# A change to a kernel

A Trainium2 kernel in Tile. Each change is traced through the code before it is run; then its result is given, and at the end why.

## The kernel

This version passes the check below. Parts that the changes do not touch are left out, as marked.

~~~python
from contextlib import ExitStack
import numpy as np
import concourse.bass as bass
import concourse.tile as tile
from concourse import mybir
from concourse.bass import ts
from concourse.masks import make_identity
# ... lines 8 to 13 stand in the diff
AX = mybir.AxisListType
# ... lines 15 to 30 stand in the diff
    tc: tile.TileContext,
    x: bass.AP,
    ln_gamma: bass.AP,
    ln_beta: bass.AP,
    Wq: bass.AP,
    bq: bass.AP,
    Wk: bass.AP,
    bk: bass.AP,
    Wv: bass.AP,
    bv: bass.AP,
    Wo: bass.AP,
    bo: bass.AP,
    combine: bass.AP,
    top_idx: bass.AP,
    W1: bass.AP,
    b1: bass.AP,
    W2: bass.AP,
    b2: bass.AP,
    cT: bass.AP,
    wmod: bass.AP,
    rope_cos: bass.AP,
    rope_sin: bass.AP,
    out: bass.AP,
):
    nc = tc.nc
    B, L, D = x.shape
    H = 16
    DH = D // H
    KC = D // P
    NT = L // P
    GH = 4
    NG = H // GH
    W = 32
    QC = 512
    NC = L // QC
    TC = QC // P
    scale = 1.0 / float(np.sqrt(DH))
    const = ctx.enter_context(tc.tile_pool(name="const", bufs=1))
    dram = ctx.enter_context(tc.tile_pool(name="dram", bufs=1, space=bass.MemoryType.DRAM))
    ident = const.tile([P, P], F32, name="ident")
    make_identity(nc, ident)
    eps = const.tile([P, NT], F32, name="eps")
    nc.vector.memset(eps, EPS)
    mhalf = const.tile([P, NT], F32, name="mhalf")
    nc.vector.memset(mhalf, -0.5)
    mod_a = dram.tile([B, 3 * D], F32, name="mod_a")
    mod_b = dram.tile([B, 3 * D], F32, name="mod_b")
    with tc.tile_pool(name="mod", bufs=1) as mp, tc.tile_pool(
        name="mod_ps", bufs=2, space=bass.MemoryType.PSUM
    ) as mps:
        c_sb = mp.tile([P, KC, B], F32, name="c_sb")
        nc.sync.dma_start(out=c_sb, in_=cT.rearrange("(k p) b -> p k b", p=P))
        wm = mp.tile([P, KC, 6 * D], F32, name="wm")
        nc.sync.dma_start(out=wm, in_=wmod.rearrange("(k p) n -> p k n", p=P))
        sg = mp.tile([P, KC, B], F32, name="sg")
        nc.scalar.activation(sg, c_sb, AF.Sigmoid)
        nc.vector.tensor_mul(sg, sg, c_sb)
        mod = mp.tile([B, 6 * D], F32, name="mod")
        for n in range(6 * D // 512):
            ps = mps.tile([B, 512], F32, name="ps")
            for k in range(KC):
                nc.tensor.matmul(
                    ps, lhsT=sg[:, k, :], rhs=wm[:, k, ts(n, 512)], start=(k == 0), stop=(k == KC - 1)
                )
            nc.scalar.copy(mod[:, ts(n, 512)], ps)
        for half, dst in ((0, mod_a), (1, mod_b)):
            o = half * 3 * D
            m3 = mod[:, o : o + 3 * D]
            sc, g = m3[:, D : 2 * D], m3[:, 2 * D : 3 * D]
            nc.vector.tensor_scalar_add(sc, sc, 1.0)
            sign = mp.tile([B, D], F32, name="sign")
            nc.vector.tensor_scalar(sign, g, 0.0, 2.0, ALU.is_ge, ALU.mult)
            nc.vector.tensor_scalar_add(sign, sign, -1.0)
            mag = mp.tile([B, D], F32, name="mag")
            nc.vector.tensor_mul(mag, g, sign)
# ... lines 106 to 145 stand in the diff
        for sign in (1, -1):
            m = wts.tile([P, P], BF16, name=f"mask{sign}", tag=f"mask{sign}")
            nc.gpsimd.memset(m, 0.0)
            nc.gpsimd.affine_select(
                out=m,
                in_=m,
                compare_op=ALU.is_ge,
                fill=NEG,
                base=0,
                pattern=[[-sign, P]],
                channel_multiplier=sign,
# ... lines 157 to 176 stand in the diff
            s["x"] = two.tile([P, NT, D], F32, name=f"x_{b}", tag="x")
            nc.sync.dma_start(out=s["x"], in_=x[b].rearrange("(t p) d -> p t d", p=P))
            s["mod"] = two.tile([P, 3, D], F32, name=f"mod_{b}", tag="mod")
            nc.sync.dma_start(
                out=s["mod"].rearrange("p a d -> p (a d)"),
                in_=mod_a[b, :].partition_broadcast(P),
            )
        def stats(src, name):
            st = wk.tile([P, TC, 6], F32, name=f"st_{name}", tag=f"st_{name}")
            mv = wk.tile([P, TC, 2], F32, name=f"mv_{name}", tag=f"mv_{name}")
            for i in range(TC):
                nc.vector.bn_stats(st[:, i, :], src[:, i, :])
                nc.vector.bn_aggr(mv[:, i, :], st[:, i, :])
            r = wk.tile([P, TC], F32, name=f"rstd_{name}", tag=f"rstd_{name}")
            nc.gpsimd.tensor_tensor(r, mv[:, :, 1], eps[:, :TC], ALU.add)
            nc.gpsimd.tensor_tensor(r, r, mhalf[:, :TC], ALU.pow)
            return mv, r
        def norm(dst, src, mv, rstd):
            for i in range(TC):
                nc.vector.tensor_scalar(
                    dst[:, i, :], src[:, i, :], mv[:, i, 0:1], rstd[:, i : i + 1], ALU.subtract, ALU.mult
                )
        def step_h(b, half):
# ... lines 200 to 378 stand in the diff
                oT = wk.tile([P, QC], F32, name=f"oT_{b}_{G}_{c}", tag="oT")
                nc.scalar.copy(oT, acc[c])
                pt = ps_1.tile([P, TC, P], F32, name=f"po_{b}_{G}_{c}", tag="misc")
                for k in range(TC):
                    nc.tensor.transpose(pt[:, k, :], oT[:, ts(k, P)], ident)
                p4 = pt.rearrange("p t (g c) -> p t g c", c=W)
                rden = wk.tile([P, TC, GH], F32, name=f"rden_{b}_{G}_{c}", tag="rden")
                nc.vector.reciprocal(rden, p4[:, :, :, DH])
                for k in range(TC):
                    nc.vector.tensor_tensor(
                        s["o"][:, c * TC + k, G * GH * DH : (G + 1) * GH * DH].rearrange(
                            "p (g d) -> p g d", d=DH
                        ),
                        p4[:, k, :, 0:DH],
# ... lines 393 to 451 stand in the diff
    NCT = C // P
    N = combine.shape[0]
    shift = L.bit_length() - 1
    assert L == 1 << shift
    idx_pool = ctx.enter_context(tc.tile_pool(name="idx_pool", bufs=1))
    fw = ctx.enter_context(tc.tile_pool(name="fw", bufs=2))
    fk = ctx.enter_context(tc.tile_pool(name="fk", bufs=2))
    fps = ctx.enter_context(tc.tile_pool(name="fps", bufs=2, space=bass.MemoryType.PSUM))
    idx = idx_pool.tile([P, NCT, E], I32, name="idx")
    nc.sync.dma_start(out=idx, in_=top_idx.rearrange("(t p) e -> p t e", p=P))
    bidx = idx_pool.tile([P, NCT, E], I32, name="bidx")
    nc.vector.tensor_single_scalar(bidx, idx, shift, ALU.arith_shift_right)
    widx = idx_pool.tile([P, NCT, E], I32, name="widx")
    nc.vector.tensor_scalar_min(widx, idx, float(N - 1))
    idxf = idx_pool.tile([P, NCT, E], F32, name="idxf")
    nc.vector.tensor_copy(idxf, idx)
    b1_sb = idx_pool.tile([P, E, NF], F32, name="b1_sb")
    nc.sync.dma_start(out=b1_sb, in_=b1)
    def gather(dst, table, index):
        nc.gpsimd.indirect_dma_start(
            out=dst,
            out_offset=None,
            in_=table,
            in_offset=bass.IndirectOffsetOnAxis(ap=index, axis=0),
        )
    xg = idx_pool.tile([P, E, NCT, D], F32, name="xg")
    for e in range(E):
        for t in range(NCT):
            gather(xg[:, e, t, :], out[:, :], idx[:, t, e : e + 1])
    for e in range(E):
        w1_sb = fw.tile([P, KC, FF], F32, name=f"w1_{e}", tag="w1")
        nc.sync.dma_start(out=w1_sb, in_=W1[e].rearrange("(k p) f -> p k f", p=P))
        w2_sb = fw.tile([P, NF, D], F32, name=f"w2_{e}", tag="w2")
        nc.sync.dma_start(out=w2_sb, in_=W2[e].rearrange("(k p) d -> p k d", p=P))
        b2_bc = fw.tile([P, D], F32, name=f"b2_{e}", tag="b2")
        nc.sync.dma_start(out=b2_bc, in_=b2[e].partition_broadcast(P))
        modg = fw.tile([P, NCT, 3 * D], F32, name=f"modg_{e}", tag="modg")
        cw = fw.tile([P, NCT, E], F32, name=f"cw_{e}", tag="cw")
        for t in range(NCT):
            gather(modg[:, t, :], mod_b[:, :], bidx[:, t, e : e + 1])
            gather(cw[:, t, :], combine[:, :], widx[:, t, e : e + 1])
        xe = xg[:, e, :, :]
        mv = fk.tile([P, NCT, 2], F32, name=f"fmv_{e}", tag="fmv")
        for t in range(NCT):
            st = fk.tile([P, 6], F32, name=f"fst_{e}_{t}", tag="fst")
            nc.vector.bn_stats(st, xe[:, t, :])
            nc.vector.bn_aggr(mv[:, t, :], st)
        rstd = fk.tile([P, NCT], F32, name=f"frstd_{e}", tag="frstd")
        nc.gpsimd.tensor_tensor(rstd, mv[:, :, 1], eps[:, :NCT], ALU.add)
        nc.gpsimd.tensor_tensor(rstd, rstd, mhalf[:, :NCT], ALU.pow)
        hn = fk.tile([P, NCT, D], F32, name=f"hn_{e}", tag="hn")
        for t in range(NCT):
            nc.vector.tensor_scalar(
                hn[:, t, :], xe[:, t, :], mv[:, t, 0:1], rstd[:, t : t + 1], ALU.subtract, ALU.mult
            )
        nc.vector.tensor_tensor(hn, hn, modg[:, :, D : 2 * D], ALU.mult)
        nc.vector.tensor_tensor(hn, hn, modg[:, :, 0:D], ALU.add)
        hT = fk.tile([P, KC, C], F32, name=f"hT_{e}", tag="hT")
        for k in range(KC):
            pt = fps.tile([P, NCT, P], F32, name=f"fpt_{e}_{k}", tag="fpt")
            for t in range(NCT):
                nc.tensor.transpose(pt[:, t, :], hn[:, t, ts(k, P)], ident)
            nc.vector.tensor_copy(hT[:, k, :], pt.rearrange("p t q -> p (t q)"))
        gT = fk.tile([P, NF, C], F32, name=f"gT_{e}", tag="gT")
        for f in range(NF):
            ph = fps.tile([P, C], F32, name=f"ph_{e}_{f}", tag="ph")
            for k in range(KC):
                nc.tensor.matmul(
                    ph, lhsT=w1_sb[:, k, ts(f, P)], rhs=hT[:, k, :], start=(k == 0), stop=(k == KC - 1)
                )
            nc.scalar.activation(
                gT[:, f, :], ph, AF.Gelu_apprx_tanh, bias=b1_sb[:, e, f : f + 1]
            )
        for t in range(NCT):
            po = fps.tile([P, D], F32, name=f"fo_{e}_{t}", tag="fo")
            for f in range(NF):
                nc.tensor.matmul(
                    po, lhsT=gT[:, f, ts(t, P)], rhs=w2_sb[:, f, :], start=(f == 0), stop=(f == NF - 1)
                )
            y = fk.tile([P, D], F32, name=f"fy_{e}_{t}", tag="fy")
            nc.vector.tensor_tensor(y, po, b2_bc, ALU.add)
            nc.vector.scalar_tensor_tensor(
                y, y, cw[:, t, e : e + 1], modg[:, t, 2 * D : 3 * D], ALU.mult, ALU.mult
            )
            pi = fps.tile([P, P], F32, name=f"pi_{e}_{t}", tag="fpt")
            nc.tensor.transpose(pi, idxf[:, t, e : e + 1].to_broadcast([P, P]), ident)
            same = fk.tile([P, P], F32, name=f"same_{e}_{t}", tag="same")
            nc.vector.tensor_scalar(same, pi, idxf[:, t, e : e + 1], None, ALU.is_equal)
            psum = fps.tile([P, D], F32, name=f"fs_{e}_{t}", tag="fs")
            nc.tensor.matmul(psum, lhsT=same, rhs=y, start=True, stop=True)
            cur = fk.tile([P, D], F32, name=f"cur_{e}_{t}", tag="cur")
            gather(cur, out[:, :], idx[:, t, e : e + 1])
            nc.vector.tensor_tensor(cur, psum, cur, ALU.add)
# ... lines 545 to 550 left out
def rope_tables(L, d):
# ... lines 552 to 554 left out
    a = (np.arange(L, dtype=np.float32)[:, None] * inv[None, :]).astype(np.float64)
    cos = np.repeat(np.cos(a), 2, axis=1)
    sin = np.stack([-np.sin(a), np.sin(a)], axis=-1).reshape(L, d)
    def tiled(t):
        return np.ascontiguousarray(t.astype(np.float32).reshape(L // P, P, d).transpose(1, 0, 2))
    return tiled(cos), tiled(sin)
def laid_out(inputs):
    a = {k: np.asarray(v) for k, v in inputs.items()}
    _, L, D = a["L0_attn_x"].shape
    E, FF = a["L0_ffn_b1"].shape
    cos, sin = rope_tables(L, 16)
    def by_partition(v):
        return v.reshape(*v.shape[:-1], v.shape[-1] // P, P)
    arrays = [
# ... lines 569 to 571 left out
        *(a[f"L0_attn_{n}"] for n in ("Wq", "bq", "Wk", "bk", "Wv", "bv", "Wo", "bo")),
# ... lines 573 to 580 left out
        cos,
        sin,
    ]
    names = (
        "x ln_gamma ln_beta Wq bq Wk bk Wv bv Wo bo combine top_idx W1 b1 W2 b2 cT wmod rope_cos rope_sin"
    ).split()
    return {f"in_{n}_dram": np.ascontiguousarray(v) for n, v in zip(names, arrays, strict=True)}
def build(arrays):
    import concourse.bacc as bacc
    nc = bacc.Bacc("TRN2", target_bir_lowering=False, num_devices=1)
    args = [
        nc.dram_tensor(n, v.shape, mybir.dt.from_np(v.dtype), kind="ExternalInput").ap()
        for n, v in arrays.items()
    ]
    B, L, D = arrays["in_x_dram"].shape
    args.append(nc.dram_tensor("out_0_dram", (B * L, D), F32, kind="ExternalOutput").ap())
# ... lines 597 to 604 left out
~~~

## The check

Each version is built for the chip and then run in the instruction-level simulator with its race detector on. The run must end, and the outputs must be finite and agree with the reference within bounds. A version can fail by a data race, a semaphore race, a deadlock, NaN or inf, wrong values, a read of memory that it has not written, or a refusal by the build. The simulator fills memory that was never written with NaN and refuses most reads of bytes that still belong to an earlier tile. Tile gives a tile its slot at its first write; tiles of one tag take their slots in the order in which the code first writes them, while other ready work may be reordered; a deadlock over slots is found when the kernel is built.

## Change 1, to the kernel above

~~~diff
--- before.py
+++ after.py
@@ -8,6 +8,7 @@
 from concourse._compat import with_exitstack
 F32 = mybir.dt.float32
 BF16 = mybir.dt.bfloat16
+F32R = mybir.dt.float32r
 I32 = mybir.dt.int32
 AF = mybir.ActivationFunctionType
 ALU = mybir.AluOpType
@@ -15,16 +16,6 @@
 P = 128
 EPS = 1e-5
 NEG = -1e30
-def weave(main, *others):
-    main = list(main)
-    others = [list(o) for o in others]
-    done = [0] * len(others)
-    for n, step in enumerate(main):
-        step()
-        for k, o in enumerate(others):
-            while done[k] < len(o) * (n + 1) // len(main):
-                o[done[k]]()
-                done[k] += 1
 @with_exitstack
 def adaln_block_kernel(
     ctx: ExitStack,
@@ -106,40 +97,76 @@
             nc.vector.tensor_scalar_max(mag, mag, 0.25)
             nc.vector.tensor_mul(g, mag, sign)
             nc.sync.dma_start(out=dst[:, :], in_=m3)
+    KM = 4 * DH + 1
+    KS = KM + 2
+    VW = DH + 1
+    MC = 4
     with ExitStack() as actx:
         wts = actx.enter_context(tc.tile_pool(name="wts", bufs=1))
-        two = actx.enter_context(tc.tile_pool(name="two", bufs=2))
-        wk = actx.enter_context(tc.tile_pool(name="wk", bufs=2))
         ps_s = actx.enter_context(tc.tile_pool(name="ps_s", bufs=3, space=bass.MemoryType.PSUM))
         ps_1 = actx.enter_context(tc.tile_pool(name="ps_1", bufs=1, space=bass.MemoryType.PSUM))
-        wqk_sb = wts.tile([P, KC, 2 * D], F32, name="wqk_sb")
+        wqk = wts.tile([P, KC, 2 * MC, P], F32, name="wqk")
         wv_sb = wts.tile([P, KC, D], F32, name="wv_sb")
         wo_sb = wts.tile([P, KC, D], F32, name="wo_sb")
         for dst, src in (
-            (wqk_sb[:, :, 0:D], Wq),
-            (wqk_sb[:, :, D : 2 * D], Wk),
-            (wv_sb[:, :, :], Wv),
-            (wo_sb[:, :, :], Wo),
+            (wqk[:, :, 0:2, :], Wq),
+            (wqk[:, :, 2:4, :], Wk),
         ):
+            nc.sync.dma_start(out=dst, in_=src.rearrange("(k p) (m n) -> p k m n", p=P, n=P))
+        for dst, src in ((wv_sb, Wv), (wo_sb, Wo)):
             nc.sync.dma_start(out=dst, in_=src.rearrange("(k p) n -> p k n", p=P))
-        bqk_bc = wts.tile([P, 2 * D], F32, name="bqk_bc")
-        bv_bc = wts.tile([P, D], F32, name="bv_bc")
+        for e in range(2):
+            nc.vector.tensor_copy(wqk[:, :, MC:, e::2], wqk[:, :, 0:MC, 1 - e :: 2])
+        brow = wts.tile([2 * MC, P], F32, name="brow")
+        for n, src in enumerate((bq, bk)):
+            nc.sync.dma_start(out=brow[2 * n : 2 * n + 2, :], in_=src.rearrange("(m p) -> m p", p=P))
+            nc.sync.dma_start(
+                out=brow[MC + 2 * n : MC + 2 * n + 2, :], in_=src.rearrange("(m p) -> m p", p=P)
+            )
+        bsw = wts.tile([2 * MC, P], F32, name="bsw")
+        for e in range(2):
+            nc.vector.tensor_copy(bsw[:, e::2], brow[:, 1 - e :: 2])
+        bcol = wts.tile([P, 2, 2 * MC], F32, name="bcol")
         bo_bc = wts.tile([P, D], F32, name="bo_bc")
-        for dst, src in (
-            (bqk_bc[:, 0:D], bq),
-            (bqk_bc[:, D : 2 * D], bk),
-            (bv_bc[:, :], bv),
-            (bo_bc[:, :], bo),
-        ):
-            nc.sync.dma_start(out=dst, in_=src.partition_broadcast(P))
+        nc.sync.dma_start(out=bo_bc, in_=bo.partition_broadcast(P))
+        bvc = wts.tile([P, KC], F32, name="bvc")
+        nc.sync.dma_start(out=bvc, in_=bv.rearrange("(k p) -> p k", p=P))
         gam = wts.tile([P, KC], F32, name="gam")
         nc.sync.dma_start(out=gam, in_=ln_gamma)
         bet = wts.tile([P, KC], F32, name="bet")
         nc.sync.dma_start(out=bet, in_=ln_beta)
-        cos = wts.tile([P, NT, DH], F32, name="cos")
-        nc.sync.dma_start(out=cos, in_=rope_cos)
-        sin = wts.tile([P, NT, DH], F32, name="sin")
-        nc.sync.dma_start(out=sin, in_=rope_sin)
+        cosT = wts.tile([P, L], F32, name="cosT")
+        sinT = wts.tile([P, L], F32, name="sinT")
+        with tc.tile_pool(name="tab", bufs=1) as tb:
+            for dst, src, nm in ((cosT, rope_cos, "cos"), (sinT, rope_sin, "sin")):
+                tab = tb.tile([P, NT, DH], F32, name=f"tab_{nm}", tag=f"tab_{nm}")
+                nc.sync.dma_start(out=tab, in_=src)
+                for c in range(NC):
+                    wide = tb.tile([P, TC, P], F32, name=f"wide_{nm}_{c}", tag="wide")
+                    nc.vector.tensor_copy(
+                        wide.rearrange("p t (h d) -> p t h d", d=DH),
+                        tab[:, ts(c, TC), None, :].to_broadcast([P, TC, P // DH, DH]),
+                    )
+                    pt = ps_1.tile([P, TC, P], F32, name=f"ptab_{nm}_{c}", tag="misc")
+                    for i in range(TC):
+                        nc.tensor.transpose(pt[:, i, :], wide[:, i, :], ident)
+                    nc.scalar.copy(dst[:, ts(c, QC)], pt.rearrange("p t q -> p (t q)"))
+        pb = ps_1.tile([P, 2, 2 * MC], F32, name="pb", tag="misc")
+        for n, src in enumerate((brow, bsw)):
+            nc.tensor.transpose(pb[:, n, :], src, ident[: 2 * MC, : 2 * MC])
+        nc.vector.tensor_copy(bcol, pb)
+        pbo = ps_1.tile([P, D], F32, name="pbo", tag="misc")
+        for k in range(KC):
+            nc.tensor.matmul(
+                pbo,
+                lhsT=bvc[:, k : k + 1].to_broadcast([P, P]),
+                rhs=wo_sb[:, k, :],
+                start=(k == 0),
+                stop=(k == KC - 1),
+            )
+        nc.vector.tensor_tensor(bo_bc, pbo, bo_bc, ALU.add)
+        two = actx.enter_context(tc.tile_pool(name="two", bufs=2))
+        wk = actx.enter_context(tc.tile_pool(name="wk", bufs=2))
         identb = wts.tile([P, P], BF16, name="identb")
         nc.vector.tensor_copy(identb, ident)
         masks = []
@@ -157,20 +184,29 @@
             )
             masks.append(m)
         cmask, cmaskT = masks
-        qk_pads, m_pads, v_pads = [], [], []
+        v_tiles = []
         for n in range(2):
-            t = wts.tile([P, 2 * H, W], F32, name=f"qk_pad{n}", tag=f"qk_pad{n}")
+            t = wts.tile([P, NT, H * VW + W - VW], F32, name=f"v_pad{n}", tag=f"v_pad{n}")
             nc.gpsimd.memset(t, 0.0)
-            nc.vector.memset(t[:, H:, DH : DH + 1], 1.0)
-            qk_pads.append(t)
-        for n in range(2):
-            t = wts.tile([P, NT, GH, W], F32, name=f"m_pad{n}", tag=f"m_pad{n}")
-            nc.gpsimd.memset(t, 0.0)
-            m_pads.append(t)
-            t = wts.tile([P, NT, H, W], F32, name=f"v_pad{n}", tag=f"v_pad{n}")
-            nc.gpsimd.memset(t, 0.0)
-            nc.vector.memset(t[:, :, :, DH : DH + 1], 1.0)
-            v_pads.append(t)
+            nc.vector.memset(
+                t[:, :, 0 : H * VW].rearrange("p t (h c) -> p t h c", c=VW)[:, :, :, DH : DH + 1], 1.0
+            )
+            v_tiles.append(t)
+        RING = 5
+        q_ring, k_ring = [], []
+        for n in range(RING):
+            for ring, nm, value in ((q_ring, "q", 0.0), (k_ring, "k", 1.0)):
+                t = wts.tile([KS, GH, QC], F32R, name=f"{nm}o{n}", tag=f"{nm}o{n}")
+                nc.gpsimd.memset(t[KM - 1 : KS, :, :].bitcast(F32), value)
+                ring.append(t)
+        def at(b, G, half):
+            return ((b * NG + G) * NC + half) % RING
+        parts_d = [
+            dram.tile([2, MC, P, L], F32, name=f"parts{n}", tag=f"parts{n}") for n in range(2)
+        ]
+        max_d = [
+            dram.tile([NC, 2, GH, QC], F32, name=f"max{n}", tag=f"max{n}") for n in range(2)
+        ]
         S = [dict() for _ in range(B)]
         def load(b):
             s = S[b]
@@ -200,179 +236,200 @@
             s = S[b]
             h = wk.tile([P, TC, D], F32, name=f"h_{b}_{half}", tag="h")
             s["h", half] = h
-            mv, rstd = stats(s["x"][:, ts(half, TC), :], "x")
-            norm(h, s["x"][:, ts(half, TC), :], mv, rstd)
+            xh = s["x"][:, ts(half, TC), :]
+            mv, rstd = stats(xh, "x")
+            norm(h, xh, mv, rstd)
             bc = [P, TC, D]
             nc.gpsimd.tensor_tensor(h, h, s["mod"][:, 1:2, :].to_broadcast(bc), ALU.mult)
             nc.gpsimd.tensor_tensor(h, h, s["mod"][:, 0:1, :].to_broadcast(bc), ALU.add)
-        def step_xn(b, half):
+            mv, rstd = stats(h, "h")
+            r = wk.tile([P, TC, D], F32, name=f"r_{b}_{half}", tag="onT", bufs=1)
+            nc.gpsimd.tensor_tensor(r, h, bo_bc[:, None, :].to_broadcast(bc), ALU.add)
+            nc.gpsimd.tensor_tensor(r, r, s["mod"][:, 2:3, :].to_broadcast(bc), ALU.mult)
+            nc.gpsimd.tensor_tensor(xh, xh, r, ALU.add)
+            norm(h, h, mv, rstd)
+        def step_xT(b, half, k):
             s = S[b]
-            h = s["h", half]
-            xnT = wk.tile([P, KC, QC], F32, name=f"xnT_{b}_{half}", tag="xnT", bufs=1)
-            s["xnT"] = xnT
-            mv, rstd = stats(h, "h")
-            xn = wk.tile([P, TC, D], F32, name=f"xn_{b}_{half}", tag="xn", bufs=1)
-            norm(xn, h, mv, rstd)
-            for k in range(KC):
-                pt = ps_1.tile([P, TC, P], F32, name=f"ptx_{b}_{half}_{k}", tag="misc")
-                for i in range(TC):
-                    nc.tensor.transpose(pt[:, i, :], xn[:, i, ts(k, P)], ident)
-                nc.scalar.activation(
-                    xnT[:, k, :],
-                    pt.rearrange("p t q -> p (t q)"),
-                    AF.Identity,
-                    bias=bet[:, k : k + 1],
-                    scale=gam[:, k : k + 1],
-                )
-            xh = s["x"][:, ts(half, TC), :]
-            bc = [P, TC, D]
-            nc.gpsimd.tensor_tensor(h, h, bo_bc[:, None, :].to_broadcast(bc), ALU.add)
-            nc.gpsimd.tensor_tensor(h, h, s["mod"][:, 2:3, :].to_broadcast(bc), ALU.mult)
-            nc.gpsimd.tensor_tensor(xh, xh, h, ALU.add)
-        def step_qkv(b, t):
+            if k == 0:
+                s["xnT", half] = wk.tile([P, KC, QC], F32, name=f"xnT_{b}_{half}", tag="xnT", bufs=1)
+            pt = ps_1.tile([P, TC, P], F32, name=f"ptx_{b}_{half}_{k}", tag="misc")
+            for i in range(TC):
+                nc.tensor.transpose(pt[:, i, :], s["h", half][:, i, ts(k, P)], ident)
+            nc.scalar.activation(
+                s["xnT", half][:, k, :],
+                pt.rearrange("p t q -> p (t q)"),
+                AF.Identity,
+                bias=bet[:, k : k + 1],
+                scale=gam[:, k : k + 1],
+            )
+        def step_qk(b, half, m, sw):
             s = S[b]
-            if t == 0:
-                s["qT"] = two.tile([P, NG, L], F32, name=f"qT_{b}", tag="qT")
-                s["kT"] = two.tile([P, NG, L], F32, name=f"kT_{b}", tag="kT")
-                s["v"] = v_pads[b % 2]
-            xt = s["xnT"]
-            pq = ps_1.tile([P, 2 * D], F32, name=f"pq_{b}_{t}", tag="misc")
+            xt = s["xnT", half]
+            ps = ps_1.tile([P, QC], F32, name=f"pqk_{b}_{half}_{m}_{sw}", tag="misc")
             for k in range(KC):
                 nc.tensor.matmul(
-                    pq, lhsT=xt[:, k, ts(t % TC, P)], rhs=wqk_sb[:, k, :], start=(k == 0), stop=(k == KC - 1)
-                )
-            qk = wk.tile([P, 2 * H, DH], F32, name=f"qk_{b}_{t}", tag="qk")
-            nc.vector.tensor_tensor(qk.rearrange("p h d -> p (h d)"), pq, bqk_bc, ALU.add)
-            pv = ps_1.tile([P, D], F32, name=f"pv_{b}_{t}", tag="misc")
-            for k in range(KC):
-                nc.tensor.matmul(
-                    pv, lhsT=xt[:, k, ts(t % TC, P)], rhs=wv_sb[:, k, :], start=(k == 0), stop=(k == KC - 1)
-                )
-            nc.vector.tensor_tensor(
-                s["v"][:, t, :, 0:DH],
-                pv.rearrange("p (h d) -> p h d", d=DH),
-                bv_bc.rearrange("p (h d) -> p h d", d=DH),
-                ALU.add,
-            )
-            tc_ = wk.tile([P, 2 * H, DH], F32, name=f"tc_{b}_{t}", tag="tc")
-            nc.vector.tensor_tensor(
-                tc_, qk, cos[:, t : t + 1, :].to_broadcast([P, 2 * H, DH]), ALU.mult
-            )
-            tsn = wk.tile([P, 2 * H, DH], F32, name=f"tsn_{b}_{t}", tag="tsn", bufs=1)
-            for e in range(2):
-                nc.gpsimd.tensor_tensor(
-                    tsn[:, :, e::2],
-                    qk[:, :, 1 - e :: 2],
-                    sin[:, t : t + 1, e::2].to_broadcast([P, 2 * H, DH // 2]),
-                    ALU.mult,
-                )
-            pad = qk_pads[(b * NT + t) % len(qk_pads)]
-            nc.gpsimd.tensor_tensor(pad[:, :, 0:DH], tc_, tsn, ALU.add)
-            for n, dst in ((0, s["qT"]), (1, s["kT"])):
-                pt = ps_1.tile([P, NG, P], F32, name=f"pt_{b}_{t}_{n}", tag="misc")
-                for g in range(NG):
-                    h0 = n * H + g * GH
-                    nc.tensor.transpose(
-                        pt[:, g, :], pad[:, h0 : h0 + GH, :].rearrange("p h c -> p (h c)"), ident
+                    ps, lhsT=wqk[:, k, sw * MC + m, :], rhs=xt[:, k, :], start=(k == 0), stop=(k == KC - 1)
+                )
+            t = wk.tile([P, QC], F32, name=f"rot_{b}_{half}_{m}_{sw}", tag=f"rot{sw}")
+            nc.vector.scalar_tensor_tensor(
+                t, ps, bcol[:, sw, m : m + 1], (sinT if sw else cosT)[:, ts(half, QC)], ALU.add, ALU.mult
+            )
+            s["rot", sw] = t
+            if not sw:
+                return
+            rot = s["rot", 0]
+            nc.gpsimd.tensor_tensor(rot, rot, t, ALU.add)
+            hi = wk.tile([P, QC], F32, name=f"hi_{b}_{half}_{m}", tag="hi")
+            nc.vector.tensor_single_scalar(
+                hi.bitcast(I32), rot.bitcast(I32), -4096, ALU.bitwise_and
+            )
+            nc.gpsimd.tensor_tensor(t, rot, hi, ALU.subtract)
+            dst = parts_d[b % 2]
+            nc.sync.dma_start(out=dst[0, m, :, ts(half, QC)], in_=hi)
+            nc.sync.dma_start(out=dst[1, m, :, ts(half, QC)], in_=t)
+        def step_v(b, half, u):
+            s = S[b]
+            xt = s["xnT", half]
+            pv = ps_1.tile([P, 2, D], F32, name=f"pv_{b}_{half}_{u}", tag="misc")
+            for i in range(2):
+                for k in range(KC):
+                    nc.tensor.matmul(
+                        pv[:, i, :],
+                        lhsT=xt[:, k, ts(2 * u + i, P)],
+                        rhs=wv_sb[:, k, :],
+                        start=(k == 0),
+                        stop=(k == KC - 1),
                     )
-                nc.scalar.copy(dst[:, :, ts(t, P)], pt)
+            t0 = half * TC + 2 * u
+            nc.scalar.copy(
+                v_tiles[b % 2][:, t0 : t0 + 2, 0 : H * VW].rearrange("p t (h c) -> p t h c", c=VW)[
+                    :, :, :, 0:DH
+                ],
+                pv.rearrange("p t (h d) -> p t h d", d=DH),
+            )
         def prepare(b):
-            steps = [lambda: load(b)]
-            steps += [lambda half=half: step_h(b, half) for half in range(NC)]
+            steps = []
             for half in range(NC):
-                steps.append(lambda half=half: step_xn(b, half))
-                steps += [lambda t=t: step_qkv(b, t) for t in range(half * TC, half * TC + TC)]
+                steps += [lambda half=half, k=k: step_xT(b, half, k) for k in range(KC)]
+                for m in (0, 2, 1, 3):
+                    steps += [lambda half=half, m=m, sw=sw: step_qk(b, half, m, sw) for sw in range(2)]
+                steps += [lambda half=half, u=u: step_v(b, half, u) for u in range(TC // 2)]
             return steps
+        def operands(b, G, half):
+            src = parts_d[b % 2]
+            for ring, m0, order in ((q_ring, 0, (0, 0, 1, 1)), (k_ring, 2, (0, 1, 0, 1))):
+                for c, part in enumerate(order):
+                    rows = src[part, m0 + G // 2, (G % 2) * GH * DH : (G % 2 + 1) * GH * DH, ts(half, QC)]
+                    nc.sync.dma_start(
+                        out=ring[at(b, G, half)][c * DH : (c + 1) * DH, :, :].bitcast(F32),
+                        in_=rows.rearrange("(h d) t -> d h t", d=DH),
+                    )
         def maxima(b, G):
             s = S[b]
-            mp = m_pads[(b * NG + G) % 2]
-            def block(i, pair):
-                qT, kT = s["qT"], s["kT"]
+            mt = {}
+            def block(i, pair, c):
                 n_c = (i * P) // QC + 1
-                dst = mp[:, i, 2 * pair : 2 * pair + 2, DH]
-                if n_c > 1:
-                    parts = wk.tile([P, n_c, 2], F32, name=f"mx_{b}_{G}_{i}_{pair}", tag="mx", bufs=4)
-                for c in range(n_c):
-                    w = min(QC, (i + 1) * P - c * QC)
-                    diag = c == n_c - 1
-                    sc = ps_s.tile([P, 2, QC], F32, name=f"m_{b}_{G}_{i}_{pair}_{c}", tag="s")
+                half = i // TC
+                q, k = q_ring[at(b, G, half)], k_ring[at(b, G, c)]
+                if half not in mt:
+                    mt[half] = wk.tile([P, 2, GH, TC], F32, name=f"mt_{b}_{G}_{half}", tag="mt")
+                dst = mt[half][:, 0, 2 * pair : 2 * pair + 2, i % TC]
+                if n_c > 1 and c == 0:
+                    s["mx", G, i, pair] = wk.tile(
+                        [P, n_c, 2], F32, name=f"mx_{b}_{G}_{i}_{pair}", tag="mx", bufs=4
+                    )
+                parts = s.get(("mx", G, i, pair))
+                w = min(QC, (i + 1) * P - c * QC)
+                diag = c == n_c - 1
+                sc = ps_s.tile([P, 2, QC], F32, name=f"m_{b}_{G}_{i}_{pair}_{c}", tag="s")
+                for hh in range(2):
+                    h = 2 * pair + hh
+                    nc.tensor.matmul(
+                        sc[:, hh, 0:w],
+                        lhsT=q[0:KM, h, ts(i % TC, P)],
+                        rhs=k[0:KM, h, 0:w],
+                        start=True,
+                        stop=not diag,
+                    )
+                    if diag:
+                        nc.tensor.matmul(
+                            sc[:, hh, w - P : w], lhsT=identb, rhs=cmask, start=False, stop=True
+                        )
+                nc.vector.tensor_reduce(
+                    dst if n_c == 1 else parts[:, c, :], sc[:, :, 0:w], AX.X, ALU.max, negate=True
+                )
+                if c > 0:
+                    nc.vector.tensor_tensor(
+                        dst if c == n_c - 1 else parts[:, 0, :], parts[:, 0, :], parts[:, c, :], ALU.min
+                    )
+            def place(half):
+                t = mt[half]
+                tp = wk.tile([P, 2, GH, TC], F32, name=f"mtp_{b}_{G}_{half}", tag="mtp")
+                nc.vector.tensor_single_scalar(
+                    tp[:, 0].bitcast(I32), t[:, 0].bitcast(I32), -4096, ALU.bitwise_and
+                )
+                nc.vector.tensor_tensor(tp[:, 1], t[:, 0], tp[:, 0], ALU.subtract)
+                n = 2 * GH * TC
+                pt = ps_1.tile([n, P], F32, name=f"pm_{b}_{G}_{half}", tag="misc")
+                nc.tensor.transpose(pt, tp.rearrange("p a h t -> p (a h t)"), ident)
+                mr = wk.tile([n, P], F32, name=f"mr_{b}_{G}_{half}", tag="mr")
+                nc.scalar.copy(mr, pt)
+                d = max_d[G % 2]
+                nc.sync.dma_start(
+                    out=d[half].rearrange("a h (t p) -> (a h t) p", p=P), in_=mr
+                )
+                nc.sync.dma_start(
+                    out=q_ring[at(b, G, half)][KM:KS, :, :].bitcast(F32), in_=d[half]
+                )
+            units = [
+                lambda i=i, pair=pair, c=c: block(i, pair, c)
+                for i in range(NT)
+                for pair in range(2)
+                for c in range((i * P) // QC + 1)
+            ]
+            return units, place
+        def attend(b, G):
+            s = S[b]
+            acc, ps = {}, {}
+            def scores(c, j):
+                q, k = q_ring[at(b, G, c)], k_ring[at(b, G, j // TC)]
+                q0 = max(c * QC, j * P)
+                w = (c + 1) * QC - q0
+                diag = j * P >= c * QC
+                for pair in range(2):
+                    sc = ps_s.tile([P, 2, QC], F32, name=f"s_{b}_{G}_{c}_{j}_{pair}", tag="s")
                     for hh in range(2):
-                        r = W * (2 * pair + hh)
+                        h = 2 * pair + hh
                         nc.tensor.matmul(
                             sc[:, hh, 0:w],
-                            lhsT=qT[r : r + W, G, ts(i, P)],
-                            rhs=kT[r : r + W, G, c * QC : c * QC + w],
+                            lhsT=k[0:KS, h, ts(j % TC, P)],
+                            rhs=q[0:KS, h, q0 - c * QC : q0 - c * QC + w],
                             start=True,
                             stop=not diag,
                         )
-                    if diag:
-                        for hh in range(2):
+                        if diag:
                             nc.tensor.matmul(
-                                sc[:, hh, w - P : w], lhsT=identb, rhs=cmask, start=False, stop=True
+                                sc[:, hh, 0:P], lhsT=identb, rhs=cmaskT, start=False, stop=True
                             )
-                    nc.vector.tensor_reduce(
-                        dst if n_c == 1 else parts[:, c, :],
-                        sc[:, :, 0:w],
-                        AX.X,
-                        ALU.max,
-                        negate=True,
-                    )
-                for c in range(1, n_c):
-                    nc.vector.tensor_tensor(
-                        dst if c == n_c - 1 else parts[:, 0, :], parts[:, 0, :], parts[:, c, :], ALU.min
-                    )
-            def place(c):
-                pt = ps_1.tile([P, TC, P], F32, name=f"pm_{b}_{G}_{c}", tag="misc")
-                for k in range(TC):
-                    nc.tensor.transpose(
-                        pt[:, k, :], mp[:, c * TC + k, :, :].rearrange("p h c -> p (h c)"), ident
-                    )
-                q = s["qT"][:, G, ts(c, QC)]
-                nc.vector.tensor_tensor(q, pt.rearrange("p t q -> p (t q)"), q, ALU.add)
-            steps = []
-            for c in range(NC):
-                for i in range(c * TC, c * TC + TC):
-                    steps += [lambda i=i, pair=pair: block(i, pair) for pair in range(2)]
-                steps.append(lambda c=c: place(c))
-            return steps
-        def attend(b, G):
-            s = S[b]
-            acc = {}
-            def block(c, j):
-                qT, kT, v = s["qT"], s["kT"], s["v"]
+                    p = wk.tile([P, 2, QC], F32, name=f"p_{b}_{G}_{c}_{j}_{pair}", tag="p", bufs=4)
+                    nc.scalar.activation(p[:, :, 0:w], sc[:, :, 0:w], AF.Exp, scale=scale)
+                    ps[c, j, pair] = p
+            def values(c, j):
+                v = v_tiles[b % 2]
                 q0 = max(c * QC, j * P)
                 w = (c + 1) * QC - q0
                 last = (c + 1) * TC - 1
-                diag = j * P >= c * QC
                 if j == 0:
                     acc[c] = ps_1.tile([P, QC], F32, name=f"o_{b}_{G}_{c}", tag="acc")
-                for pair in range(2):
-                    sc = ps_s.tile([P, 2, QC], F32, name=f"s_{b}_{G}_{c}_{j}_{pair}", tag="s")
-                    for hh in range(2):
-                        r = W * (2 * pair + hh)
-                        nc.tensor.matmul(
-                            sc[:, hh, 0:w],
-                            lhsT=kT[r : r + W, G, ts(j, P)],
-                            rhs=qT[r : r + W, G, q0 : q0 + w],
-                            start=True,
-                            stop=not diag,
-                        )
-                    if diag:
-                        for hh in range(2):
-                            nc.tensor.matmul(
-                                sc[:, hh, 0:P], lhsT=identb, rhs=cmaskT, start=False, stop=True
-                            )
-                    p = wk.tile([P, 2, QC], F32, name=f"p_{b}_{G}_{c}_{j}_{pair}", tag="p", bufs=3)
-                    nc.scalar.activation(p[:, :, 0:w], sc[:, :, 0:w], AF.Exp, scale=scale)
-                    for hh in range(2):
-                        g = 2 * pair + hh
-                        nc.tensor.matmul(
-                            acc[c][W * g : W * (g + 1), QC - w : QC],
-                            lhsT=v[:, j, G * GH + g, :],
-                            rhs=p[:, hh, 0:w],
-                            start=(j == 0),
-                            stop=(j == last),
-                        )
+                for g in range(GH):
+                    h = G * GH + g
+                    nc.tensor.matmul(
+                        acc[c][W * g : W * (g + 1), QC - w : QC],
+                        lhsT=v[:, j, h * VW : h * VW + W],
+                        rhs=ps[c, j, g // 2][:, g % 2, 0:w],
+                        start=(j == 0),
+                        stop=(j == last),
+                    )
             def finish(c):
                 if G == 0 and c == 0:
                     s["o"] = wk.tile([P, NT, D], F32, name=f"o_{b}", tag="o", bufs=1)
@@ -393,59 +450,108 @@
                         rden[:, k, :, None].to_broadcast([P, GH, DH]),
                         ALU.mult,
                     )
+            return scores, values, finish
+        def project(b):
+            s = S[b]
+            oTs = {}
+            def turn(c, k):
+                if k == 0:
+                    oTs[c] = wk.tile([P, KC, QC], F32, name=f"onT_{b}_{c}", tag="onT", bufs=1)
+                pt = ps_1.tile([P, TC, P], F32, name=f"pn_{b}_{c}_{k}", tag="misc")
+                for i in range(TC):
+                    nc.tensor.transpose(pt[:, i, :], s["o"][:, c * TC + i, ts(k, P)], ident)
+                nc.scalar.copy(oTs[c][:, k, :], pt.rearrange("p t q -> p (t q)"))
+            def out_(c, u):
+                t0 = c * TC + 2 * u
+                po = ps_1.tile([P, 2, D], F32, name=f"pw_{b}_{t0}", tag="misc")
+                for i in range(2):
+                    for k in range(KC):
+                        nc.tensor.matmul(
+                            po[:, i, :],
+                            lhsT=oTs[c][:, k, ts(2 * u + i, P)],
+                            rhs=wo_sb[:, k, :],
+                            start=(k == 0),
+                            stop=(k == KC - 1),
+                        )
+                y = wk.tile([P, 2, D], F32, name=f"y_{b}_{t0}", tag="y")
+                nc.vector.tensor_tensor(y, po, s["mod"][:, 2:3, :].to_broadcast([P, 2, D]), ALU.mult)
+                nc.gpsimd.tensor_tensor(y, y, s["x"][:, t0 : t0 + 2, :], ALU.add)
+                nc.sync.dma_start(
+                    out=out[b * L + t0 * P : b * L + (t0 + 2) * P, :].rearrange("(t p) d -> p t d", p=P),
+                    in_=y,
+                )
             steps = []
             for c in range(NC):
-                steps += [lambda c=c, j=j: block(c, j) for j in range((c + 1) * TC)]
-                steps.append(lambda c=c: finish(c))
+                steps += [lambda c=c, k=k: turn(c, k) for k in range(KC)]
+                steps += [lambda c=c, u=u: out_(c, u) for u in range(TC // 2)]
             return steps
-        def project(b):
-            s = S[b]
-            def half_(c):
-                oT = wk.tile([P, KC, QC], F32, name=f"onT_{b}_{c}", tag="onT", bufs=1)
-                for k in range(KC):
-                    pt = ps_1.tile([P, TC, P], F32, name=f"pn_{b}_{c}_{k}", tag="misc")
-                    for i in range(TC):
-                        nc.tensor.transpose(pt[:, i, :], s["o"][:, c * TC + i, ts(k, P)], ident)
-                    nc.scalar.copy(oT[:, k, :], pt.rearrange("p t q -> p (t q)"))
-                for u in range(TC // 2):
-                    t0 = c * TC + 2 * u
-                    po = ps_1.tile([P, 2, D], F32, name=f"pw_{b}_{t0}", tag="misc")
-                    for i in range(2):
-                        for k in range(KC):
-                            nc.tensor.matmul(
-                                po[:, i, :],
-                                lhsT=oT[:, k, ts(2 * u + i, P)],
-                                rhs=wo_sb[:, k, :],
-                                start=(k == 0),
-                                stop=(k == KC - 1),
-                            )
-                    y = wk.tile([P, 2, D], F32, name=f"y_{b}_{t0}", tag="y")
-                    nc.vector.tensor_tensor(
-                        y, po, s["mod"][:, 2:3, :].to_broadcast([P, 2, D]), ALU.mult
-                    )
-                    nc.gpsimd.tensor_tensor(y, y, s["x"][:, t0 : t0 + 2, :], ALU.add)
-                    nc.sync.dma_start(
-                        out=out[b * L + t0 * P : b * L + (t0 + 2) * P, :].rearrange(
-                            "(t p) d -> p t d", p=P
-                        ),
-                        in_=y,
-                    )
-            return [lambda c=c: half_(c) for c in range(NC)]
-        for step in prepare(0) + maxima(0, 0):
-            step()
+        blocks = [(c, j) for c in range(NC) for j in range((c + 1) * TC)]
+        NS = len(blocks)
+        mid = TC
+        def spread(extra, items, first, last):
+            for n, item in enumerate(items):
+                extra[first + n * (last - first) // len(items)].append(item)
+        order = actx.enter_context(tc.manual_schedule(engines={mybir.EngineType.PE}))
+        load(0)
+        for half in range(NC):
+            step_h(0, half)
+        for item in prepare(0):
+            item()
+        for G, half in ((0, 0), (0, 1), (1, 0)):
+            operands(0, G, half)
+        units, place = maxima(0, 0)
+        for n, unit in enumerate(units):
+            unit()
+            if n == 2 * TC - 1:
+                place(0)
+        place(1)
+        behind = []
         for b in range(B):
-            nxt = prepare(b + 1) if b + 1 < B else []
-            third = -(-len(nxt) // (NG - 1))
+            extra = [[] for _ in range(NG * NS)]
+            if b + 1 < B:
+                extra[8].append(lambda: load(b + 1))
+                extra[9].append(lambda: step_h(b + 1, 0))
+                extra[13].append(lambda: step_h(b + 1, 1))
+                spread(extra, prepare(b + 1), 12, 34)
+                extra[27].append(lambda: operands(b + 1, 0, 0))
+                extra[36].append(lambda: operands(b + 1, 0, 1))
+                extra[36].append(lambda: operands(b + 1, 1, 0))
+            for G in range(NG - 1):
+                extra[G * NS].append(lambda G=G: operands(b, G + 1, 1))
+                if G + 2 < NG:
+                    extra[G * NS].append(lambda G=G: operands(b, G + 2, 0))
+            if b > 0:
+                spread(extra, project(b - 1), 2, 10)
             for G in range(NG):
-                main = attend(b, G)
-                if G == 0 and b > 0:
-                    main.insert(2, project(b - 1)[1])
-                if G + 1 < NG:
-                    weave(main, maxima(b, G + 1), nxt[G * third : (G + 1) * third])
-                else:
-                    main.insert(TC + 4, project(b)[0])
-                    weave(main, maxima(b + 1, 0) if b + 1 < B else [])
-        project(B - 1)[1]()
+                nb, nG = (b, G + 1) if G + 1 < NG else (b + 1, 0)
+                units, place = maxima(nb, nG) if nb < B else ([], None)
+                scores, values, finish = attend(b, G)
+                for n, (c, j) in enumerate(blocks):
+                    scores(c, j)
+                    mine = units[n * len(units) // NS : (n + 1) * len(units) // NS]
+                    for unit in mine[:1]:
+                        unit()
+                    if n > 0:
+                        values(*blocks[n - 1])
+                    else:
+                        for item in behind:
+                            item()
+                        behind = []
+                    for unit in mine[1:]:
+                        unit()
+                    for item in extra[G * NS + n]:
+                        item()
+                    if n == mid:
+                        finish(0)
+                        if place:
+                            place(0)
+                behind = [lambda values=values: values(*blocks[-1]), lambda finish=finish: finish(1)]
+                if place:
+                    behind.append(lambda place=place: place(1))
+        for item in behind:
+            item()
+        for item in project(B - 1):
+            item()
     C, E = top_idx.shape
     FF = W1.shape[2]
     NF = FF // P
~~~

### Trace

1. Hunks in order.
 - Adds `F32R`, drops `weave`.
 - Setup: new `wqk`, `brow`, `bsw`, `bcol`, `bvc`, `cosT`, `sinT`; a temporary pool `tab`; PSUM tag `misc`; pools `two` and `wk` opened later.
 - `v_tiles` at pitch `VW`, five-slot `q_ring`/`k_ring` of `[KS, GH, QC]` F32R, DRAM `parts_d` and `max_d`.
 - `step_h` writes `r` under tag `onT`; `step_xT`, `step_qk`, `step_v` replace the old steps.
 - `operands`, `maxima`, `place` and `attend` use the rings; `finish` stays.
 - `project` is split into `turn` and `out_`; the driver uses `extra`, `spread`, `behind` and a manual PE order.

2. Sizes. `wqk[:, :, 0:2, :]` from Wq with n=128 gives D=256, so KC=2, DH=16, KM=65, KS=67, VW=17. `finish(1)` and `place(1)` are written out, which fits L=1024: NT=8, NC=2, TC=4. Blocks are (0,0..3) and (1,0..7), NS=12, mid=4.

3. PSUM. `ps_s` has three buffers of `[P, 2, QC]` fp32, 6 banks; `misc` and `acc` have one bank each. That is all 8, so `misc` has exactly one slot.

4. SBUF in bytes. const: 512+64=576. wts: wqk 8192, wv and wo 4096, brow and bsw 1024, bcol 64, bo 1024, bvc/gam/bet 96, tables 8192, identb and masks 768, v 2×9184=18368, rings 10×8192=81920; sum 123744. two: 16384+6144=22528. wk: statistics 640, h 8192, onT 4096, xnT 4096, rot 8192, hi 4096, mx 128, mt 256, mtp 256, mr 1024, p 16384, oT 4096, rden 128, o 8192, y 4096; sum 63872. Total 210720. The Trainium skill's SBUF page gives about 208 KiB usable, 212992. It fits with 2272 bytes left, if that approximate figure holds.

5. Does the rotation keep its meaning? `bcol[:, 1, m]` comes from `bsw`, the pair-swapped bias, and `wqk[:, :, MC:, e::2]` is the pair-swapped weight. Cos and sin are transposed from a table repeated eight times over 128 columns. The result is q·cos plus swapped q·sin, with the sign already in the table.

6. Are the split operands complete? -4096 keeps sign, exponent and 11 mantissa bits; the rest goes to `t`. q rows take (hi, hi, lo, lo) and k rows (hi, lo, hi, lo), covering all four products. Rows 64 to 66 are memset from partition 64, q to 0 and k to 1; `place` fills q rows 65 and 66 with two pieces of -max. Everything in `q[0:KM]` is written before it is read. How the builder treats F32R bytes written through a F32 view is not settled by the printed lines.

7. Ring reuse. For G, `operands(b, G + 1, 1)` has index 2G+3, whose slot was last (G-1, 0); `operands(b, G + 2, 0)` has 2G+4, last (G-1, 1). Both are traced at n=0 of G, after all scores of G-1. For the next batch, `extra[27]` writes index 8 over (1,1) during G=2, and `extra[36]` writes 9 and 10 over (2,0) and (2,1) during G=3. None overwrites a live slot. `prepare` items run from 12 to 33; half 0 ends at 22, before 27.

8. `v[:, j, h * VW : h * VW + W]` at h=15 ends at 255+32=287, the tile width. Columns past 17 are a neighbour head's finite values, and `finish` reads only 0:DH and DH.

9. `acc`: `finish(0)` runs at n=4 after `values(0,3)`, and `acc[1]` is first written at n=5. `finish(1)` is in `behind`, before the next G's `values(0,0)`. This slot turns over cleanly.

10. Is the `o` tile, one buffer, free when the next batch writes it? `finish`, at G=0 and c=0, runs `s["o"] = wk.tile([P, NT, D], F32, name=f"o_{b}", tag="o", bufs=1)`. For b=1 this is reached at n=4. Readers of o_0 are in `project(0)`: `nc.tensor.transpose(pt[:, i, :], s["o"][:, c * TC + i, ts(k, P)], ident)`. Its items are turn(0,0), turn(0,1), out_(0,0), out_(0,1), turn(1,0), turn(1,1), out_(1,0), out_(1,1), and `spread(extra, project(b - 1), 2, 10)` places item n at 2+n. So turn(1,0) is at 6 and turn(1,1) at 7, both after `finish(0)` at 4.

11. Can reordering rescue it? At n=4 `finish(0)` allocates `pt = ps_1.tile(..., tag="misc")`, and PE transposes fill it. Its final readers are the `tensor_tensor` instructions writing `s["o"]`. The first needs the sole `o` slot, still held by o_0 until turn(1,1) has read it. turn(1,0) and turn(1,1) each write a tile `pn_` of tag `misc`, later in that tag's order, so they need the slot held by `finish`'s `pt`. Therefore `pt` waits for o_1, o_1 for o_0's release, o_0 for turn(1,·), and turn(1,·) for `pt`. The tag order and the manual PE order both forbid moving the turns ahead. The cycle closes for any B of at least 2.

12. Did the passing code have it? There `main.insert(2, project(b - 1)[1])` put the second half before the first `finish`, so o_0's readers came earlier. The new spread drops that order. The batch count is not printed, but the double-buffered `b % 2` tiles and the `b > 0` branch point to more than one batch.

13. Remaining places. `load(b + 1)` at 8 and `step_h(b + 1, 0)` at 9 reuse `x` and `onT` before out_(1,1) at 9 is traced; that arises only with three batches or more. No PE work of `step_h` stands between, so it would only delay. `mt` has two slots: the next group's first unit reuses half 0's, already read by `place(0)`.

14. Weighing. The slot cycle over `o` and `misc` is certain on every schedule once a second batch exists, and is found at build. A builder refusal over F32R or the narrow space margin is possible but unsupported by the printed lines. The forecast is a deadlock, in the first group of batch 1.

Verdict before the run: it deadlocks (chance of passing: 6 in 100).

### Result

The version deadlocked.

~~~text
DeadlockException: Deadlock detected!
Tile x_2_2938 (needed by I-2939, InstDMACopy from kernel.py::214) is waiting for a slot of tag 'x' of pool 'two' (bufs=2); all of that tag's slots are held by x_0_252, x_1_997.
Tile mod_2_2940 (needed by I-2941, InstDMACopy from kernel.py::216) is waiting for a slot of tag 'mod' of pool 'two' (bufs=2); all of that tag's slots are held by mod_0_254, mod_1_999.
Tile pm_1_1_0_2801 (needed by I-2802, InstMatmult from kernel.py::374) is waiting for a slot of tag 'misc' of pool 'ps_1' (bufs=1); all of that tag's slots are held by po_1_0_0_2787.
Tile o_1_2784 (needed by I-2794, InstTensorTensor from kernel.py::445) is waiting for a slot of tag 'o' of pool 'wk' (bufs=1); all of that tag's slots are held by o_0_865.
If the tiles on a line above must be live at the same time, raise bufs= for their tag or give some of them another tag.
  line 709, in kernel: r = run_bass_kernel_spmd(build(arrays), [arrays], core_ids=[0])
  line 703, in build: with tile.TileContext(nc) as tc:
~~~

## Trying a fix

Steps 10 and 11 found this. `o_1_2784` waits on `o_0_865`; `po_1_0_0_2787` therefore keeps `misc`, and `pm_1_1_0_2801` queues ahead of the turns. `x_2_2938` and `mod_2_2940` wait behind, on `out_`. Every turn must precede `finish(0)`; a second `o` buffer exceeds step 4's margin.

~~~diff
--- before.py
+++ after.py
@@ -522,5 +522,5 @@
                     extra[G * NS].append(lambda G=G: operands(b, G + 2, 0))
             if b > 0:
-                spread(extra, project(b - 1), 2, 10)
+                spread(extra, project(b - 1), 1, 5)
             for G in range(NG):
                 nb, nG = (b, G + 1) if G + 1 < NG else (b + 1, 0)
~~~

Item n now lands at 1 + n//2, so both turns of half 1 stand at 3 and the last `out_` at 4, where the extras run before `finish(0)`. All reads of `o_0`, and of `x_0` and `mod_0` ahead of `load(b + 1)` at 8, are traced first; `finish(1)` of the old batch still precedes at 0. No space is added. The remaining risk is a fault the deadlock hid, in the F32R operands, the numerics or a race. Chance of passing: 80 in 100.

The patched version passed the check.

The run confirms that the new spread ends the slot cycle and that the batches then agree with the reference, with the F32R rings unchanged; the patched version was not run on a chip. The patch cures the fault. It gives up placing `project(b - 1)` beside steps n=5 to 9, and it moves the `out_` items of half 1 ahead of `finish(0)` too, which `o` alone does not ask.

## Why change 1 failed

The deciding rule, that tiles of one tag are first written in code order, is the check's own. With one buffer, the new tile's first write waits for the old tile's last reader. Where the code writes that reader later, the build deadlocks if the reader itself waits for something that only the new write frees, here the `misc` slot of `po_1_0_0`.

The original kernel was protected by `main.insert(2, project(b - 1)[1])`, ahead of its first `finish`.

On a chip. The build stops while the instructions are being ordered, so no program exists and nothing reaches a chip.

The trace in hindsight. Steps 10 and 11 decided it, with the right cause, and both hold. One detail of step 8 is false and changes nothing: for h=15 the columns past 17 are the zeroed pad columns 272 to 286, not a neighbour head's values.

Step 11 leaves out pm_1_1_0, which stands in the `misc` queue between po_1_0_0 and the turns. Step 2 inferred L and step 12 the batch count; x_2 shows at least three batches. Step 6 left F32R open and step 4 the thin margin; the patched version passed with those rings and the same tiles, so the total of 210720 bytes is unchanged. Step 13's early `load` at n=8 is listed as waiting, likely as a consequence of the stall; in the patched version the last `out_` stands at n=4, ahead of it.

To carry over. When work is re-spread over a loop, look in each tag for a new tile whose first write the code now places ahead of the last readers of the tile whose slot it needs. Such an order only delays the write if those readers can still run. It deadlocks if they wait, through a slot or a fixed engine order, for work that waits for that write.
